# A change to a kernel

A Trainium2 kernel in raw Bass. Each change is traced through the code before it is run; then its result is given, and at the end why.

## The inputs

From the reference program:

~~~python
kernel_name = 'mk_conv_preact_d2_conv_nhwc1024_r4_ba72b6'
~~~

The reference program's inputs, by name, type and shape:

~~~text
x: float32 [8, 16, 16, 256]
L0_conv_w_qkv0: float32 [256, 768]
L0_conv_w_out0: float32 [256, 256]
L0_conv_w_qkv1: float32 [256, 768]
L0_conv_w_out1: float32 [256, 256]
L1_conv_Wq: float32 [256, 256]
L1_conv_bq: float32 [256]
L1_conv_Wk: float32 [256, 256]
L1_conv_bk: float32 [256]
L1_conv_Wv: float32 [256, 256]
L1_conv_bv: float32 [256]
L1_conv_Wo: float32 [256, 256]
L1_conv_bo: float32 [256]
L1_conv_sigma: float32 [1]
~~~

## The kernel

This version passes the check below. Parts that the changes do not touch are left out, as marked.

~~~python
import concourse.bass as bass
from concourse import mybir
from contextlib import ExitStack
FP32 = mybir.dt.float32
FP32R = mybir.dt.float32r
INT32 = mybir.dt.int32
ALU = mybir.AluOpType
ACT = mybir.ActivationFunctionType
AX = mybir.AxisListType
BATCHES, SIDE, DIM = 8, 16, 256
TOKENS = SIDE * SIDE
P = 128
TT = TOKENS // P
CC = DIM // P
# ... lines 15 to 35 left out
def build(nc, x, w_qkv0, w_out0, w_qkv1, w_out1, wq, bq, wk, bk, wv, bv, wo, bo, sigma, out):
    with ExitStack() as ctx:
        def sb(name, shape, dt=FP32):
            return ctx.enter_context(nc.sbuf_tensor(name, shape, dt))
        def sem(name):
            return ctx.enter_context(nc.semaphore(name))
# ... lines 42 to 92 left out
        rstd, nbias = [t[:, 0, :] for t in coef], [t[:, 1, :] for t in coef]
        xn = [sb(f"xn{k}", [P, CC, TOKENS]) for k in range(2)]
# ... lines 95 to 128 left out
        bank = [ctx.enter_context(nc.psum_tensor(f"bank{i}", [P, 512], FP32)) for i in range(8)]
        kv_bank = bank[2:4]
        qkv_bank = bank[4:6]
        ot_bank = [bank[3], bank[3]]
        y_bank, t_bank = bank[6], bank[7]
        last_y_bank, last_x_bank, last_t_bank = bank[2], [bank[3], bank[6]], [bank[4], bank[5]]
        late_s_bank, late_at_bank, late_pv_bank = [bank[0], bank[2]], bank[0], bank[5]
        last_s_bank, last_at_bank, last_pv_bank = [bank[3], bank[4]], [bank[2], bank[6]], [bank[7], bank[3]]
        o_last = o_even[:, :, :, :].rearrange("p h m a -> p (h m a)").rearrange("p (c n) -> p c n", c=CC)
        t_last, vp_last, at_last, y_last, x1b_last = x_in, x_res, q[:, 0, :, :], q[:, 1, :, :], k_v[:, 0, 0, :, :]
        attn_last, exp_col_last, log_col_last = wl1[:, 0, :, :], wl1[:, 1, :, :], wl1[:, 2, :, :]
        exp_row_last, log_row_last = wl1[:, 3, :, 0:P], wl1[:, 3, :, P:2 * P]
        t_late, vp_late, at_late = [wqkv_in[:, i // CC, i % CC, 0:2 * DIM].rearrange("p (c n) -> p c n", c=CC) for i in range(3)]
        proj_bank, q_bank = [bank[0], bank[2], bank[4], bank[5]], [bank[7], bank[0]]
        norm_bank = [bank[1], bank[6]]
        first_bank = [bank[0], bank[3]]
        fold_bank, values_fold_bank, first_q_bank = bank[7], bank[1], bank[7]
        xt_first = attn
        vp_banks, at_bank, pv_bank = [bank[6], bank[7]], bank[7], bank[1]
        x_loaded, x_half_loaded, stored = sem("x_loaded"), sem("x_half_loaded"), sem("stored")
        w_loaded = [sem(f"w_loaded{i}") for i in range(2)]
        qk_loaded, first_half_ready = sem("qk_loaded"), sem("first_half_ready")
        wout_loaded, l1_loaded, bias_loaded = sem("wout_loaded"), sem("l1_loaded"), sem("bias_loaded")
        iota_done, const_step, consts_ready = sem("iota_done"), sem("const_step"), sem("consts_ready")
        blank_ready = sem("blank_ready")
        head_ready = sem("head_ready")
        w_hi_done, w_split = sem("w_hi_done"), sem("w_split")
        fold_ready, fold_hi_done, fold_split = sem("fold_ready"), sem("fold_hi_done"), sem("fold_split")
        wot_ready, wot_done, bias_step = sem("wot_ready"), sem("wot_done"), sem("bias_step")
        r_split = sem("r_split")
        xt_ready = [sem(f"xt_ready{k}") for k in range(2)]
        norm_step = [sem(f"norm_step{k}") for k in range(2)]
        mv_cleared = sem("mv_cleared")
        var_ready = [sem(f"var_ready{k}") for k in range(2)]
# ... lines 163 to 168 stand in the diff
        kv_proj, kv_taken = sem("kv_proj"), sem("kv_taken")
        v_cleared, v_placed = sem("v_cleared"), [sem(f"v_placed{axis}") for axis in range(2)]
        q_proj, q_taken = sem("q_proj"), sem("q_taken")
        pe_waited = sem("pe_waited")
        kv_ready, o_ready = sem("kv_ready"), sem("o_ready")
        kv_masked, kv_masked_act = sem("kv_masked"), sem("kv_masked_act")
        o_even_done, o_done, ot_ready = sem("o_even_done"), sem("o_done"), sem("ot_ready")
        o_hi_done, o_lo_done = sem("o_hi_done"), sem("o_lo_done")
        y_ready, x1_ready, x1b_ready = sem("y_ready"), sem("x1_ready"), sem("x1b_ready")
        t_ready, t_hi_done, t_lo_done = sem("t_ready"), sem("t_hi_done"), sem("t_lo_done")
        row_done = sem("row_done")
        vp_ready, vp_hi_done, vp_lo_done = sem("vp_ready"), sem("vp_hi_done"), sem("vp_lo_done")
        s_ready, logits_done, max_ready = sem("s_ready"), sem("logits_done"), sem("max_ready")
        exp_done, sums_inverted = sem("exp_done"), sem("sums_inverted")
        soft_step, attn_ready = sem("soft_step"), sem("attn_ready")
        at_ready, at_hi_done, at_lo_done = sem("at_ready"), sem("at_hi_done"), sem("at_lo_done")
        pv_ready, out_ready = sem("pv_ready"), sem("out_ready")
        last_o_taken = sem("last_o_taken")
        late_t_taken, late_v_taken, late_at_taken = sem("late_t_taken"), sem("late_v_taken"), sem("late_at_taken")
        late_max, late_exp, late_inverse, half_stored = sem("late_max"), sem("late_exp"), sem("late_inverse"), sem("half_stored")
        x1_half, last_norm, last_hi, last_split = sem("x1_half"), sem("last_norm"), sem("last_hi"), sem("last_split")
        last_t_ready, last_t_taken, last_v_taken = sem("last_t_ready"), sem("last_t_taken"), sem("last_v_taken")
        last_logits, last_max, last_exp, last_inverse = sem("last_logits"), sem("last_max"), sem("last_exp"), sem("last_inverse")
        last_scaled, last_weights_ready = sem("last_scaled"), sem("last_weights_ready")
        last_at_ready, last_at_taken, last_pv_ready, last_y_ready = (sem("last_at_ready"), sem("last_at_taken"),
                                                                     sem("last_pv_ready"), sem("last_y_ready"))
        x_dram = x.rearrange("b h w d -> b (h w) d")
        out_dram = out.rearrange("b h w d -> b (h w) d")
        def by_axis(ap, axis):
            return ap.rearrange("p (h w) -> p w h", h=SIDE) if axis == 0 else ap.rearrange("p (h w) -> p h w", h=SIDE)
        LAST = BATCHES - 1
        block = ctx.enter_context(nc.Block())
# ... lines 201 to 257 left out
        def _(pool):
# ... lines 259 to 261 left out
            def turn(b):
# ... lines 263 to 265 left out
                for c in range(CC):
                    pool.tensor_tensor(xt_lo[:, c, :].rearrange("p (w h) -> p w h", w=SIDE), by_axis(xn[0][:, c, :], 0),
# ... lines 268 to 285 left out
            def add_bias(b):
                pool.wait_ge(x1_ready, b + 1)
                pool.wait_ge(out_ready, b)
                for t in range(TT):
                    last = pool.tensor_tensor(x1b[:, t, :], x1[:, t, :], bias_out[:, :], ALU.add)
# ... lines 291 to 299 left out
            def weights(b):
                pool.wait_ge(sums_inverted, b + 1)
                pool.tensor_tensor(attn[:, :, :], exp_col[:, :, :], inv_sum[:, 1, :].unsqueeze(2).broadcast_to([P, TT, TOKENS]), ALU.mult)
                pool.tensor_tensor(row_weights[:, :, :], exp_row[:, :, :], inv_sum[:, 0, :].unsqueeze(2).broadcast_to([P, TT, P]),
                                   ALU.mult).then_inc(soft_step, 1)
                pool.wait_ge(soft_step, b + 1)
                for t in range(TT):
                    own = attn[:, t, t * P:(t + 1) * P]
                    last = pool.tensor_tensor(own, row_weights[:, t, :], own, ALU.add)
                last.then_inc(attn_ready, 1)
            inverse_root(0, 1)
            turn(1)
            inverse_root(0, 2)
            inverse_root(1, 0)
            turn(2)
            pool.wait_ge(bias_step, 5)
            add_bias(0)
            with pool.Fori(1, LAST - 1) as b:
                batch(b, True)
            batch(LAST - 1, False)
            pool.wait_ge(x1_ready, BATCHES)
            for t in range(TT):
                last = pool.tensor_tensor(x1b_last[:, t, :], x1[:, t, :], bias_out[:, :], ALU.add)
            last.then_inc(x1b_ready, 1)
            inverse_root(1, LAST)
            for t in range(TT):
                pool.wait_ge(late_inverse, t + 1)
                pool.tensor_tensor(attn[:, t, :], exp_col[:, t, :], inv_sum[:, 1, t:t + 1].broadcast_to([P, TOKENS]), ALU.mult)
                pool.tensor_tensor(row_weights[:, t, :], exp_row[:, t, :], inv_sum[:, 0, t:t + 1].broadcast_to([P, P]), ALU.mult
                                   ).then_inc(soft_step, 1)
                pool.wait_ge(soft_step, LAST + t)
                own = attn[:, t, t * P:(t + 1) * P]
                last = pool.tensor_tensor(own, row_weights[:, t, :], own, ALU.add)
            last.then_inc(attn_ready, 1)
        @block.scalar
        def _(act):
            act.dma_start(x_in[:, 1, :], x_dram[0, P:TOKENS, :]).then_inc(x_half_loaded, 16)
            act.dma_start(wl1[:, 1, :, :], wk.rearrange("(c p) n -> p c n", p=P)).then_inc(qk_loaded, 16)
            for axis, w in ((1, w_qkv1), (0, w_qkv0)):
                act.dma_start(wqkv_in[:, axis, 1, :], w[P:DIM, :]).then_inc(w_loaded[axis], 16)
            act.dma_start(wl1[:, 2, :, :], wv.rearrange("(c p) n -> p c n", p=P)).then_inc(l1_loaded, 16)
            act.dma_start(wout_in[:, 1, :, :], w_out1.rearrange("(c p) n -> p c n", p=P)).then_inc(wout_loaded, 16)
            def normalise(k, b):
                act.wait_ge(coef_ready[k], b + 1)
# ... lines 344 to 350 stand in the diff
            def take_kv(b, i):
                axis, t = tile_of(i)
                src = proj_bank[i]
                act.wait_ge(kv_proj, TILES * b + i + 1)
                act.activation(k_v[:, axis, t, :, :].rearrange("p i d -> p (i d)"), src[:, :], ACT.Copy).then_inc(kv_taken, 1)
            def place_rest(b):
                act.wait_ge(kv_taken, TILES * (b + 1))
                for s in range(BY_SYNC, SEQS):
                    tokens = slice(s * SIDE, (s + 1) * SIDE)
                    act.dma_start(v_wide[tokens, 0, :, s % NEAR, :], k_v[tokens, 0, :, 1, :]).then_inc(v_placed[0], 16)
            def take_q(b, i, scale=1.0, bank=None):
                act.wait_ge(q_proj, 2 * b + i + 1)
                act.activation(q[:, 1 - i, :, :].rearrange("p c n -> p (c n)"), (bank or q_bank[i])[:, :], ACT.Copy, scale=scale).then_inc(q_taken, 1)
            def mask_kv(b, axis):
                act.wait_ge(kv_ready, 2 * b + 2 - axis)
                for head in range(FOUR // HEAD):
                    own = slice(head % 2 * HEAD, (head % 2 + 1) * HEAD)
                    last = act.activation(kv[axis][:, 1, :, :, :, head // 2, own].rearrange("p t c s e -> p (t c s) e"),
                                          kv_bank[1][:, :].rearrange("p (a e) -> p a e", e=PAIR)[:, :, own], ACT.Copy,
                                          scale=head_scale[:, head:head + 1])
                last.then_inc(kv_masked_act, 1)
            def take_even(b, axis):
                act.wait_ge(o_ready, 2 * b + 2 - axis)
                for r in range(HALVES):
                    src = qkv_bank[r][:, :].rearrange("p (m s a) -> p m s a", m=TT * CC, s=2)
                    act.activation(o_even[:, r, :, :], src[:, :, 0, :], ACT.Copy, scale=parity[:, 0:1]).then_inc(o_even_done, 1)
            def split_o(b, axis, banks=ot_bank):
                act.wait_ge(ot_ready, 2 * b + 2 - axis)
                for c in range(CC):
                    last = act.activation(by_axis(o_hi[:, axis, c, :], axis),
                                          banks[1 - axis][:, c * TOKENS:(c + 1) * TOKENS].rearrange("p (s i) -> p s i", s=SIDE), ACT.Copy)
                last.then_inc(o_hi_done, 1)
            def exponentials(b, t):
# ... lines 384 to 387 left out
                               accum_out=exp_sum[:, 1, t:t + 1]).then_inc(exp_done, 1)
            def split_attn(b, src=at_bank):
                act.wait_ge(at_ready, b + 1)
                act.activation(at_hi[:, :, :, :].rearrange("p j i q -> p (j i q)"), src[:, :], ACT.Copy).then_inc(at_hi_done, 1)
            def high_t(b):
                act.wait_ge(t_ready, b + 1)
                for c in range(CC):
                    last = act.activation(t_hi[:, c, :], t_bank[:, c * TOKENS:(c + 1) * TOKENS], ACT.Identity, bias=c1[:, c:c + 1])
                last.then_inc(t_hi_done, 1)
            def high_values(b, t):
                act.wait_ge(vp_ready, TT * b + t + 1)
                act.activation(vp_hi[:, t, :], vp_banks[t][:, 0:DIM], ACT.Copy).then_inc(vp_hi_done, 1)
            def attention(b):
                take_even(b, 1)
                high_t(b - 1)
                high_values(b - 1, 0)
                mask_kv(b, 0)
                high_values(b - 1, 1)
                take_even(b, 0)
                split_o(b, 1)
                take_kv(b + 1, 0)
                take_kv(b + 1, 1)
                split_o(b, 0)
                exponentials(b - 1, 0)
                exponentials(b - 1, 1)
                take_q(b + 1, 0)
            def project(b, far):
                if far:
                    normalise(0, b + 2)
                take_kv(b + 1, 2)
                take_kv(b + 1, 3)
                split_attn(b - 1)
                if not far:
                    place_rest(b + 1)
                take_q(b + 1, 1)
                normalise(1, b)
                mask_kv(b + 1, 1)
            def high_q(axis):
                act.wait_ge(w_loaded[axis], 32)
                act.activation(wqkv_hi[:, axis, :, 0:DIM], wqkv_in[:, axis, :, 0:DIM], ACT.Copy, scale=DIM ** -0.5)
            def high_kv(axis):
                act.activation(wqkv_hi[:, axis, :, DIM:3 * DIM], wqkv_in[:, axis, :, DIM:3 * DIM], ACT.Copy).then_inc(w_hi_done, 1)
            act.wait_ge(const_step, 1)
            act.activation(head_f[:, :], head_i[:, :], ACT.Copy).then_inc(head_ready, 1)
            def normalise_first():
                act.wait_ge(coef_ready[0], 1)
                act.activation(xn[0][:, 0, :], first_bank[0][:, 0:TOKENS], ACT.Identity,
                               bias=nbias[0][:, 0:1], scale=rstd[0][:, 0:1]).then_inc(xn_ready[0], 1)
            def place_first():
                act.wait_ge(v_cleared, 2)
                act.wait_ge(kv_taken, TT)
                for s in range(NEAR):
                    tokens = slice(s * SIDE, (s + 1) * SIDE)
                    act.dma_start(v_wide[tokens, 1, :, s % NEAR, :], k_v[tokens, 1, :, 1, :]).then_inc(v_placed[1], 16)
            def high_out():
                act.wait_ge(wout_loaded, 32)
                act.activation(wout_hi[:, :, :, :].rearrange("p a c n -> p (a c n)"),
                               wout_in[:, :, :, :].rearrange("p a c n -> p (a c n)"), ACT.Copy).then_inc(w_hi_done, 1)
            def high_fold(dst, step, src=y_bank):
                act.wait_ge(fold_ready, step)
                act.activation(dst[:, :, 0:DIM], src[:, :].rearrange("p (c n) -> p c n", c=CC), ACT.Copy).then_inc(fold_hi_done, 1)
            normalise_first()
            high_q(1)
            high_kv(1)
            high_q(0)
            high_kv(0)
            take_kv(0, 0)
            take_kv(0, 1)
            high_fold(g_hi, 1)
            place_first()
            take_kv(0, 2)
            take_kv(0, 3)
            act.wait_ge(kv_taken, TILES)
            for s in range(SEQS - FEW, SEQS):
                tokens = slice(s * SIDE, (s + 1) * SIDE)
                act.dma_start(v_wide[tokens, 0, :, s % NEAR, :], k_v[tokens, 0, :, 1, :]).then_inc(v_placed[0], 16)
            act.wait_ge(consts_ready, 2)
            take_q(0, 0, DIM ** -0.5, first_q_bank)
            mask_kv(0, 1)
            take_q(0, 1, DIM ** -0.5, first_q_bank)
            high_out()
            take_even(0, 1)
            mask_kv(0, 0)
            normalise(0, 1)
            take_even(0, 0)
            split_o(0, 1)
            take_kv(1, 0)
            take_q(1, 0)
            take_kv(1, 1)
            split_o(0, 0)
            take_kv(1, 2)
            normalise(0, 2)
            take_kv(1, 3)
            high_fold(wvo_hi, 3, values_fold_bank)
            mask_kv(1, 1)
            take_q(1, 1)
            normalise(1, 0)
            with act.Fori(1, LAST - 1) as b:
                attention(b)
                project(b, True)
            attention(LAST - 1)
            project(LAST - 1, False)
            take_even(LAST, 1)
            mask_kv(LAST, 0)
            split_o(LAST, 1, [bank[0], None])
            act.wait_ge(t_ready, LAST)
            for c in range(CC):
                last = act.activation(t_late[:, c, :], t_bank[:, c * TOKENS:(c + 1) * TOKENS], ACT.Identity, bias=c1[:, c:c + 1])
            last.then_inc(late_t_taken, 1)
            take_even(LAST, 0)
            act.wait_ge(ot_ready, 2 * BATCHES)
            act.activation(by_axis(o_last[:, 0, :], 0), bank[3][:, 0:TOKENS].rearrange("p (s i) -> p s i", s=SIDE), ACT.Copy
                           ).then_inc(last_o_taken, 1)
            for t in range(TT):
                act.wait_ge(vp_ready, TT * (LAST - 1) + t + 1)
                act.activation(vp_late[:, t, :], vp_banks[t][:, 0:DIM], ACT.Copy).then_inc(late_v_taken, 1)
            act.wait_ge(coef_ready[1], BATCHES)
            act.wait_ge(s_ready, TT * LAST)
            act.activation(xn[1][:, 0, :], last_x_bank[0][:, 0:TOKENS], ACT.Identity, bias=nbias[1][:, 0:1], scale=rstd[1][:, 0:1]
                           ).then_inc(last_norm, 1)
            act.wait_ge(last_norm, 1)
            act.activation(xn_hi[1][:, 0, :], xn[1][:, 0, :], ACT.Copy).then_inc(last_hi, 1)
            def late_exponentials(t):
                act.wait_ge(late_max, t + 1)
                act.activation(exp_row[:, t, :], log_row[:, t, :], ACT.Exp, bias=neg_max[:, 0, t:t + 1], accum_out=exp_sum[:, 0, t:t + 1])
                act.activation(exp_col[:, t, :], log_col[:, t, :], ACT.Exp, bias=neg_max[:, 1, t:t + 1], accum_out=exp_sum[:, 1, t:t + 1]
                               ).then_inc(late_exp, 1)
            def take_last_values(t):
                act.wait_ge(vp_ready, TT * LAST + t + 1)
                act.activation(vp_last[:, t, :], vp_banks[t][:, 0:DIM], ACT.Copy).then_inc(last_v_taken, 1)
            def last_exponentials(t):
                act.wait_ge(last_max, t + 1)
# ... lines 520 to 540 left out
        def _(dve):
# ... lines 542 to 560 left out
            def statistics(k, b, banks=None):
                banks = banks or [norm_bank[k]] * CC
                dve.wait_ge(xt_ready[k], b + 1)
                for c in range(CC):
                    last = dve.bn_stats(moments[k][:, c, :], banks[c][:, c * TOKENS:(c + 1) * TOKENS])
                last.then_inc(norm_step[k], 1)
                dve.wait_ge(norm_step[k], STEPS * b + 1)
                dve.memset(gate[:, :], 0.0)
                for c in range(CC):
                    last = dve.bn_aggr(mv[k][:, :, c], moments[k][:, c, :])
                last.then_inc(norm_step[k], 1)
            def group_variance(k, b):
                dve.wait_ge(norm_step[k], STEPS * b + 2)
                dve.transpose(turned_mv[k][:, 0:2, :], mv[k][:, :, :]).then_inc(norm_step[k], 1)
                dve.wait_ge(norm_step[k], STEPS * b + 3)
                dve.tensor_reduce(group_sum[k][:, :], turned_mv[k][:, 0, :].rearrange("p (g i) -> p g i", g=GROUPS), AX.X, ALU.add
                                  ).then_inc(norm_step[k], 1)
                dve.wait_ge(norm_step[k], STEPS * b + 4)
                dve.scalar_tensor_tensor(off_mean[k][:, :].rearrange("p (g i) -> p g i", g=GROUPS),
                                         group_sum[k][:, :].unsqueeze(2).broadcast_to([P, GROUPS, GROUP]), 1.0 / GROUP,
                                         turned_mv[k][:, 0, :].rearrange("p (g i) -> p g i", g=GROUPS), ALU.mult, ALU.subtract
                                         ).then_inc(norm_step[k], 1)
                dve.wait_ge(norm_step[k], STEPS * b + 5)
                dve.tensor_tensor(turned_mv[k][:, 2, :], off_mean[k][:, :], off_mean[k][:, :], ALU.mult).then_inc(norm_step[k], 1)
                dve.wait_ge(norm_step[k], STEPS * b + 6)
                dve.tensor_reduce(square_sum[k][:, :], turned_mv[k][:, 1:3, :].rearrange("p s (g i) -> p g s i", g=GROUPS), AX.XY, ALU.add
                                  ).then_inc(norm_step[k], 1)
                dve.wait_ge(norm_step[k], STEPS * b + 7)
                dve.tensor_scalar(var_eps[k][:, :], square_sum[k][:, :], 1.0 / GROUP, EPS, ALU.mult, ALU.add).then_inc(var_ready[k], 1)
            def coefficients(k, b):
                dve.wait_ge(rstd_ready[k], b + 1)
                dve.scalar_tensor_tensor(rstd_nbias[k][:, 1, :], group_sum[k][:, :], -1.0 / GROUP, rstd_nbias[k][:, 0, :], ALU.mult, ALU.mult
                                         ).then_inc(norm_step[k], 1)
# ... lines 594 to 601 stand in the diff
            def mask_kv(b, axis):
                dve.wait_ge(kv_ready, 2 * b + 2 - axis)
                for pair in range(2):
                    last = dve.tensor_tensor(kv[axis][:, 0, :, :, :, pair, :].rearrange("p t c s e -> p (t c s) e"),
                                             kv_bank[0][:, :].rearrange("p (a e) -> p a e", e=PAIR),
                                             block_mask[:, pair * PAIR:(pair + 1) * PAIR].unsqueeze(1).broadcast_to([P, TT * CC * NEAR, PAIR]),
                                             ALU.mult)
                last.then_inc(kv_masked, 1)
            def take_odd(b, axis):
                for r in range(HALVES):
                    dve.wait_ge(o_even_done, 4 * b + 2 * (1 - axis) + r + 1)
                    src = qkv_bank[r][:, :].rearrange("p (m s a) -> p m s a", m=TT * CC, s=2)
                    last = dve.scalar_tensor_tensor(
                        o_tok[:, axis, :, :].rearrange("p t (c h a) -> p (t c) h a", c=CC, h=HALVES)[:, :, r, :],
                        src[:, :, 1, :], parity[:, 1:2], o_even[:, r, :, :], ALU.mult, ALU.add)
                last.then_inc(o_done, 1)
            def split_o(b, axis, banks=ot_bank):
                dve.wait_ge(o_hi_done, 2 * b + 2 - axis)
                for c in range(CC):
                    last = dve.tensor_tensor(by_axis(o_lo[:, axis, c, :], axis),
                                             banks[1 - axis][:, c * TOKENS:(c + 1) * TOKENS].rearrange("p (s i) -> p s i", s=SIDE),
                                             by_axis(o_hi[:, axis, c, :].bitcast(FP32), axis), ALU.subtract)
                last.then_inc(o_lo_done, 1)
            def logits(b, t, s_bank):
                dve.wait_ge(row_done, TT * (b + 1))
                dve.wait_ge(s_ready, TT * (b + 1))
                dve.scalar_tensor_tensor(log_row[:, t, :], s_bank[:, t * TOKENS + t * P:t * TOKENS + (t + 1) * P],
                                         row_term[:, t:t + 1], row_mask[:, :], ALU.add, ALU.add)
                dve.scalar_tensor_tensor(log_col[:, t, :], s_bank[:, t * TOKENS:(t + 1) * TOKENS],
                                         row_term[:, t:t + 1], col_mask[:, t, :], ALU.add, ALU.add).then_inc(logits_done, 1)
            def maxima(b):
                dve.wait_ge(logits_done, TT * (b + 1))
                dve.tensor_reduce(neg_max[:, 0, :], log_row[:, :, :], AX.X, ALU.max, negate=True)
# ... lines 635 to 639 left out
            def final_sum(b, src=pv_bank):
# ... lines 641 to 643 left out
                dve.tensor_tensor(y_out[:, :, :].rearrange("p t d -> p (t d)"), src[:, :],
                                  x1b[:, :, :].rearrange("p t d -> p (t d)"), ALU.add).then_inc(out_ready, 1)
# ... lines 646 to 648 left out
            def low_t(b):
                dve.wait_ge(t_hi_done, b + 1)
                for c in range(CC):
                    last = dve.scalar_tensor_tensor(t_lo[:, c, :], t_bank[:, c * TOKENS:(c + 1) * TOKENS], c1[:, c:c + 1],
                                                    t_hi[:, c, :].bitcast(FP32), ALU.add, ALU.subtract)
                last.then_inc(t_lo_done, 1)
            def low_values(b, t):
                dve.wait_ge(vp_hi_done, TT * b + t + 1)
                dve.tensor_scalar(row_term[:, t:t + 1], vp_banks[t][:, DIM:DIM + 1], s0[:, :], None, ALU.add).then_inc(row_done, 1)
                dve.tensor_tensor(vp_lo[:, t, :], vp_banks[t][:, 0:DIM], vp_hi[:, t, :].bitcast(FP32), ALU.subtract
                                  ).then_inc(vp_lo_done, 1)
            def attention(b, far):
                take_odd(b, 1)
                low_t(b - 1)
                low_values(b - 1, 0)
                mask_kv(b, 0)
                low_values(b - 1, 1)
                logits(b - 1, 0, y_bank)
                logits(b - 1, 1, y_bank)
                take_odd(b, 0)
                split_o(b, 1)
                maxima(b - 1)
                if far:
                    statistics(0, b + 2)
                split_o(b, 0)
                if far:
                    group_variance(0, b + 2)
            def add_residual(b):
                dve.wait_ge(y_ready, b + 1)
                dve.wait_ge(res_loaded, 16 * (b + 1))
                dve.wait_ge(x1b_ready, b)
                dve.tensor_tensor(x1[:, :, :].rearrange("p t d -> p (t d)"), y_bank[:, :],
                                  x_res[:, :, :].rearrange("p t d -> p (t d)"), ALU.add).then_inc(x1_ready, 1)
            def project(b, far):
                invert_sums(b - 1)
                add_residual(b)
                if far:
                    coefficients(0, b + 2)
                statistics(1, b)
# ... lines 688 to 693 stand in the diff
                if far:
                    dve.wait_ge(q_proj, 2 * (b + 1) + 1)
                    split_xn(0, b + 2)
            def low_qkv(axis):
                dve.wait_ge(w_hi_done, 2 - axis)
                dve.scalar_tensor_tensor(wqkv_lo[:, axis, :, 0:DIM], wqkv_in[:, axis, :, 0:DIM], DIM ** -0.5,
                                         wqkv_hi[:, axis, :, 0:DIM].bitcast(FP32), ALU.mult, ALU.subtract)
                dve.tensor_tensor(wqkv_lo[:, axis, :, DIM:3 * DIM], wqkv_in[:, axis, :, DIM:3 * DIM],
                                  wqkv_hi[:, axis, :, DIM:3 * DIM].bitcast(FP32), ALU.subtract).then_inc(w_split, 1)
            def low_out():
                dve.wait_ge(w_hi_done, 3)
                dve.tensor_tensor(wout_lo[:, :, :, :].rearrange("p a c n -> p (a c n)"), wout_in[:, :, :, :].rearrange("p a c n -> p (a c n)"),
                                  wout_hi[:, :, :, :].rearrange("p a c n -> p (a c n)").bitcast(FP32), ALU.subtract).then_inc(w_split, 1)
            def low_fold(lo, hi, step, src=y_bank):
                dve.wait_ge(fold_hi_done, step)
                dve.tensor_tensor(lo[:, :, 0:DIM], src[:, :].rearrange("p (c n) -> p c n", c=CC),
                                  hi[:, :, 0:DIM].bitcast(FP32), ALU.subtract).then_inc(fold_split, 1)
            def take_wo():
                dve.wait_ge(wot_ready, 1)
                dve.tensor_copy(wo_t[:, :, :].rearrange("p c n -> p (c n)"), y_bank[:, :]).then_inc(wot_done, 1)
            def take_columns():
                dve.wait_ge(fold_ready, 2)
                const(dve.tensor_copy(r_col[:, :], fold_bank[:, DIM:DIM + CC]))
                dve.tensor_copy(c1[:, :], fold_bank[:, DIM + CC:DIM + 2 * CC]).then_inc(bias_step, 1)
                dve.tensor_copy(s0[:, :], fold_bank[:, DIM + 2 * CC:DIM + 2 * CC + 1]).then_inc(bias_step, 1)
                dve.tensor_tensor(bias_out[:, :], fold_bank[:, 0:DIM], bo_row[:, :], ALU.add).then_inc(bias_step, 1)
            def low_values_weights():
                dve.tensor_copy(wvo_hi[:, :, DIM:WIDE], r_col[:, :].unsqueeze(2).broadcast_to([P, CC, WIDE - DIM])).then_inc(r_split, 1)
                low_fold(wvo_lo, wvo_hi, 2, values_fold_bank)
                dve.wait_ge(r_split, 1)
                dve.tensor_tensor(wvo_lo[:, :, DIM:WIDE], r_col[:, :].unsqueeze(2).broadcast_to([P, CC, WIDE - DIM]),
                                  wvo_hi[:, :, DIM:WIDE].bitcast(FP32), ALU.subtract).then_inc(r_split, 1)
            def make_mask(i):
# ... lines 727 to 729 left out
                dve.tensor_tensor(dist, dist, dist, ALU.mult)
                const(dve.tensor_scalar(outside, ji[:, across, 0:width], same, -FAR, ALU.not_equal, ALU.mult))
                const(dve.scalar_tensor_tensor(mask, dist, neg_gw[:, :], outside, ALU.mult, ALU.add))
# ... lines 733 to 740 left out
            dve.tensor_scalar(parity[:, 0:1], parity[:, 1:2], -1.0, 1.0, ALU.mult, ALU.add).then_inc(consts_ready, 1)
            coefficients(0, 0)
            dve.wait_ge(coef_ready[0], 1)
            dve.tensor_scalar(xn[0][:, 1, :], first_bank[1][:, TOKENS:2 * TOKENS], rstd[0][:, 1:2], nbias[0][:, 1:2],
                              ALU.mult, ALU.add).then_inc(first_half_ready, 1)
            dve.wait_ge(first_half_ready, 1)
            dve.wait_ge(xn_ready[0], 1)
            for c in (1, 0):
                last = dve.tensor_copy(xt_first[:, c, :].rearrange("p (w h) -> p w h", w=SIDE), by_axis(xn[0][:, c, :], 0))
            last.then_inc(turned, 1)
            low_qkv(1)
            low_qkv(0)
            low_fold(g_lo, g_hi, 1)
            dve.wait_ge(bias_loaded, 5 * 16)
            dve.memset(scratch[:, 0, 0:P], 1.0).then_inc(bias_step, 1)
            dve.wait_ge(bias_step, 1)
            for c in range(CC):
                dve.tensor_scalar(bq_rep[:, c, :], scratch[:, 0, 0:P], bias_in[:, 0, c:c + 1], None, ALU.mult)
                last = dve.tensor_scalar(bv2_rep[:, c, :], scratch[:, 0, 0:P], bias_in[:, 2, c:c + 1], 2.0, ALU.mult, ALU.mult)
            last.then_inc(bias_step, 1)
            dve.wait_ge(bias_step, 2)
            const(dve.tensor_tensor(neg_gw[:, :], sig[:, :], sig[:, :], ALU.mult))
            const(dve.tensor_scalar(neg_gw[:, :], neg_gw[:, :], -2.0, None, ALU.mult))
            dve.reciprocal(neg_gw[:, :], neg_gw[:, :])
            for t in range(TT):
                last = dve.tensor_scalar(hcol[:, t:t + 1], pi[:, 1:2], float(t * SIDE // TT), None, ALU.add)
            const(last)
            masks = [(row_mask[:, :], P, 2, pi[:, 2:3], 1, pi[:, 1:2])]
            masks += [(col_mask[:, t, :], TOKENS, 1, hcol[:, t:t + 1], 2, pi[:, 2:3]) for t in range(TT)]
            make_mask(0)
            take_wo()
            make_mask(1)
            mask_kv(0, 1)
            statistics(0, 1)
            group_variance(0, 1)
            take_odd(0, 1)
            mask_kv(0, 0)
            coefficients(0, 1)
            split_xn(0, 1)
            take_odd(0, 0)
# ... lines 781 to 789 stand in the diff
            split_xn(0, 2)
            statistics(1, 0)
# ... lines 792 to 797 stand in the diff
            with dve.Fori(1, LAST - 1) as b:
                attention(b, True)
                project(b, True)
            attention(LAST - 1, False)
            project(LAST - 1, False)
            take_odd(LAST, 1)
            mask_kv(LAST, 0)
            split_o(LAST, 1, [bank[0], None])
            take_odd(LAST, 0)
            dve.wait_ge(ot_ready, 2 * BATCHES)
            dve.tensor_copy(by_axis(o_last[:, 1, :], 0), bank[4][:, TOKENS:2 * TOKENS].rearrange("p (s i) -> p s i", s=SIDE)
                            ).then_inc(last_o_taken, 1)
            def late_row_term(t):
                dve.wait_ge(late_v_taken, t + 1)
                dve.tensor_scalar(row_term[:, t:t + 1], vp_banks[t][:, DIM:DIM + 1], s0[:, :], None, ALU.add).then_inc(row_done, 1)
            def late_logits(t):
                dve.wait_ge(row_done, TT * (LAST - 1) + t + 1)
                dve.wait_ge(s_ready, TT * (LAST - 1) + t + 1)
                s_part = late_s_bank[t][:, t * TOKENS:(t + 1) * TOKENS]
                dve.scalar_tensor_tensor(log_row[:, t, :], s_part[:, t * P:(t + 1) * P], row_term[:, t:t + 1], row_mask[:, :], ALU.add, ALU.add)
                dve.scalar_tensor_tensor(log_col[:, t, :], s_part, row_term[:, t:t + 1], col_mask[:, t, :], ALU.add, ALU.add
                                         ).then_inc(logits_done, 1)
            def late_maxima(t):
                dve.wait_ge(logits_done, TT * (LAST - 1) + t + 1)
                dve.tensor_reduce(neg_max[:, 0, t:t + 1], log_row[:, t, :], AX.X, ALU.max, negate=True)
                dve.tensor_reduce(neg_max[:, 1, t:t + 1], log_col[:, t, :], AX.X, ALU.max, negate=True).then_inc(late_max, 1)
            def late_invert(t):
                dve.wait_ge(late_exp, t + 1)
                dve.reciprocal(inv_sum[:, :, t], exp_sum[:, :, t]).then_inc(late_inverse, 1)
            late_row_term(0)
            dve.wait_ge(y_ready, BATCHES)
            dve.wait_ge(res_loaded, 16 * BATCHES)
            dve.wait_ge(x1b_ready, LAST)
            for t, done in ((0, x1_half), (1, x1_ready)):
                dve.tensor_tensor(x1[:, t, :], last_y_bank[:, t * DIM:(t + 1) * DIM], x_res[:, t, :], ALU.add).then_inc(done, 1)
            statistics(1, LAST, last_x_bank)
# ... lines 834 to 840 stand in the diff
                              ALU.mult, ALU.add).then_inc(last_split, 1)
            dve.wait_ge(last_split, 1)
            dve.tensor_copy(xn_hi[1][:, 1, :], xn[1][:, 1, :]).then_inc(last_split, 1)
            dve.wait_ge(last_split, 2)
# ... lines 845 to 850 stand in the diff
            dve.wait_ge(last_t_ready, 2)
            dve.tensor_scalar(t_last[:, 1, :], last_t_bank[1][:, TOKENS:2 * TOKENS], c1[:, 1:2], None, ALU.add).then_inc(last_t_taken, 1)
            late_maxima(1)
            def last_logits_of(t):
                dve.wait_ge(last_v_taken, t + 1)
                dve.tensor_scalar(row_term[:, t:t + 1], vp_banks[t][:, DIM:DIM + 1], s0[:, :], None, ALU.add).then_inc(row_done, 1)
                dve.wait_ge(row_done, TT * LAST + t + 1)
                dve.wait_ge(s_ready, TT * LAST + t + 1)
                s_part = last_s_bank[t][:, 0:TOKENS]
                dve.scalar_tensor_tensor(log_row_last[:, t, :], s_part[:, t * P:(t + 1) * P], row_term[:, t:t + 1], row_mask[:, :],
                                         ALU.add, ALU.add).then_inc(last_logits, 1)
                dve.scalar_tensor_tensor(log_col_last[:, t, :], s_part, row_term[:, t:t + 1], col_mask[:, t, :],
                                         ALU.add, ALU.add).then_inc(last_logits, 1)
                dve.wait_ge(last_logits, 2 * t + 1)
                dve.tensor_reduce(neg_max_last[:, 0, t:t + 1], log_row_last[:, t, :], AX.X, ALU.max, negate=True)
                dve.wait_ge(last_logits, 2 * t + 2)
                dve.tensor_reduce(neg_max_last[:, 1, t:t + 1], log_col_last[:, t, :], AX.X, ALU.max, negate=True).then_inc(last_max, 1)
            last_logits_of(0)
            late_invert(1)
            last_logits_of(1)
            for t in range(TT):
                dve.wait_ge(last_exp, t + 1)
                dve.reciprocal(inv_sum_last[:, :, t], exp_sum_last[:, :, t]).then_inc(last_inverse, 1)
                dve.wait_ge(last_inverse, t + 1)
                dve.tensor_scalar(attn_last[:, t, :], exp_col_last[:, t, :], inv_sum_last[:, 1, t:t + 1], None, ALU.mult).then_inc(last_scaled, 1)
                dve.wait_ge(last_scaled, t + 1)
                own = attn_last[:, t, t * P:(t + 1) * P]
                dve.scalar_tensor_tensor(own, exp_row_last[:, t, :], inv_sum_last[:, 0, t:t + 1], own, ALU.mult, ALU.add
                                         ).then_inc(last_weights_ready, 1)
            def last_sum(t):
                dve.wait_ge(x1b_ready, BATCHES)
                dve.wait_ge(last_pv_ready, t + 1)
                dve.tensor_tensor(y_last[:, t, :], last_pv_bank[t][:, 0:DIM], x1b_last[:, t, :], ALU.add).then_inc(last_y_ready, 1)
# ... lines 884 to 887 left out
        def _(pe):
# ... lines 889 to 1028 left out
            def fold_values(m):
                pe.wait_ge(xn_ready[0], 3)
# ... lines 1031 to 1035 left out
            def transpose_x(b):
                pe.wait_ge(x_loaded, 16 * (b + 1))
                transpose_tokens(x_in, norm_bank[0]).then_inc(xt_ready[0], 1)
# ... lines 1039 to 1060 left out
            def transpose_x1(b):
                pe.wait_ge(x1_ready, b + 1)
                transpose_tokens(x1, norm_bank[1]).then_inc(xt_ready[1], 1)
            def project(b, far):
# ... lines 1065 to 1072 left out
                if far:
                    pe.wait_ge(xn_ready[0], b + 3)
# ... lines 1075 to 1091 left out
            def first_kv(i):
                axis, t = tile_of(i)
                x_first = xt_first if axis == 0 else xn[0]
                if i == 0:
                    pe.wait_ge(w_loaded[1], 32)
                    pe.wait_ge(xn_ready[0], 1)
# ... lines 1098 to 1103 left out
            def first_q(i):
                axis = 1 - i
                x_first = xt_first if axis == 0 else xn[0]
# ... lines 1107 to 1168 left out
            def plain_scores(t, t_plain, dst):
                for c in range(CC):
                    last = pe.matmul(dst, t_plain[:, c, t * P:(t + 1) * P], xn[1][:, c, :], start=(c == 0), stop=(c == CC - 1))
# ... lines 1172 to 1274 left out
~~~

## The check

Each version is built for the chip and then run in the instruction-level simulator with its race detector on. The run must end, and the outputs must be finite and agree with the reference within bounds. A version can fail by a data race, a semaphore race, a deadlock, NaN or inf, wrong values, a read of memory that it has not written, or a refusal by the build. The simulator fills memory that was never written with NaN and refuses most reads of bytes that still belong to an earlier tile.

## Change 1, to the kernel above

~~~diff
--- before.py
+++ after.py
@@ -163,6 +163,7 @@
         rstd_ready = [sem(f"rstd_ready{k}") for k in range(2)]
         coef_ready = [sem(f"coef_ready{k}") for k in range(2)]
         xn_ready = [sem(f"xn_ready{k}") for k in range(2)]
+        xn_second_half = sem("xn_second_half")
         xn_hi_done = [sem(f"xn_hi_done{k}") for k in range(2)]
         xn_split = [sem(f"xn_split{k}") for k in range(2)]
         res_loaded, turned = sem("res_loaded"), sem("turned")
@@ -344,7 +345,7 @@
                 act.wait_ge(xn_split[k], b - 1 if k == 0 else b)
                 if k == 0:
                     act.wait_ge(turned, b)
-                for c in range(CC):
+                for c in range(CC if k == 0 else 1):
                     last = act.activation(xn[k][:, c, :], norm_bank[k][:, c * TOKENS:(c + 1) * TOKENS], ACT.Identity,
                                           bias=nbias[k][:, c:c + 1], scale=rstd[k][:, c:c + 1])
                 last.then_inc(xn_ready[k], 1)
@@ -594,8 +595,14 @@
                 dve.wait_ge(norm_step[k], STEPS * b + STEPS)
                 dve.transpose(coef[k][:, :, :], rstd_nbias[k][:, :, :].unsqueeze(3).broadcast_to([P, 2, GROUPS, GROUP])
                               ).then_inc(coef_ready[k], 1)
+            def normalise_second_half(b):
+                dve.wait_ge(coef_ready[1], b + 1)
+                dve.tensor_scalar(xn[1][:, 1, :], norm_bank[1][:, TOKENS:2 * TOKENS], rstd[1][:, 1:2], nbias[1][:, 1:2],
+                                  ALU.mult, ALU.add).then_inc(xn_second_half, 1)
             def split_xn(k, b):
                 dve.wait_ge(xn_ready[k], b + 1)
+                if k == 1:
+                    dve.wait_ge(xn_second_half, b + 1)
                 dve.tensor_copy(xn_hi[k][:, :, :], xn[k][:, :, :]).then_inc(xn_hi_done[k], 1)
                 dve.wait_ge(xn_hi_done[k], b if k == 0 else b + 1)
                 dve.tensor_tensor(xn_lo[k][:, :, :], xn[k][:, :, :], xn_hi[k][:, :, :].bitcast(FP32), ALU.subtract).then_inc(xn_split[k], 1)
@@ -688,6 +695,7 @@
                 group_variance(1, b)
                 split_attn(b - 1)
                 coefficients(1, b)
+                normalise_second_half(b)
                 mask_kv(b + 1, 1)
                 split_xn(1, b)
                 final_sum(b - 1)
@@ -781,9 +789,9 @@
             take_columns()
             split_o(0, 1)
             low_out()
+            split_o(0, 0)
             statistics(0, 2)
             group_variance(0, 2)
-            split_o(0, 0)
             coefficients(0, 2)
             add_residual(0)
             dve.wait_ge(kv_proj, TILES + TT)
@@ -792,6 +800,7 @@
             group_variance(1, 0)
             make_mask(2)
             coefficients(1, 0)
+            normalise_second_half(0)
             low_values_weights()
             mask_kv(1, 1)
             split_xn(1, 0)
@@ -834,7 +843,6 @@
             group_variance(1, LAST)
             late_logits(0)
             coefficients(1, LAST)
-            late_maxima(0)
             dve.wait_ge(coef_ready[1], BATCHES)
             dve.wait_ge(s_ready, TT * LAST)
             dve.tensor_scalar(xn[1][:, 1, :], last_x_bank[1][:, TOKENS:2 * TOKENS], rstd[1][:, 1:2], nbias[1][:, 1:2],
@@ -845,6 +853,7 @@
             dve.tensor_tensor(xn_lo[1][:, 1, :], xn[1][:, 1, :], xn_hi[1][:, 1, :].bitcast(FP32), ALU.subtract).then_inc(last_split, 1)
             dve.wait_ge(last_hi, 1)
             dve.tensor_tensor(xn_lo[1][:, 0, :], xn[1][:, 0, :], xn_hi[1][:, 0, :].bitcast(FP32), ALU.subtract).then_inc(last_split, 1)
+            late_maxima(0)
             late_row_term(1)
             late_logits(1)
             late_invert(0)
~~~

### Trace

1. The hunks in order.
 - A new semaphore `xn_second_half`.
 - ACT `normalise(k, b)` loops over `range(CC if k == 0 else 1)`, so for k=1 it writes only `xn[1][:, 0, :]`, from `norm_bank[1]`.
 - DVE gets `normalise_second_half`, which reads `norm_bank[1][:, 256:512]` and writes `xn[1][:, 1, :]`. `split_xn(1, b)` gains a wait.
 - The helper is called in `project` and once before the loop.
 - `split_o(0, 0)` moves ahead of `statistics(0, 2)`.
 - `late_maxima(0)` moves behind the last split of `xn[1]`.

2. Counts of the new semaphore. The increments come from `normalise_second_half(0)` and from `project(b, ...)` for b=1..6. The waits in `split_xn(1, b)` ask b+1. At b=0 the count is 1, at b=3 it is 4, and at b=6 it is 7. Only DVE increments it, one at a time, and each wait follows its increment on the same queue. For b=LAST neither helper is used: `last_split` and `last_hi` serve there. This closes.

3. `xn_ready[1]` still gets one increment per `normalise(1, b)`: with the range of 1, `last` is the c=0 activation. Both halves are covered before `dve.tensor_copy(xn_hi[1]...)`: half 0 by `xn_ready[k] >= b + 1`, half 1 by `xn_second_half >= b + 1`. No unwritten or stale half is read.

4. Operands of the new instruction: one PSUM FP32 input, two `[P, 1]` FP32 scalars in SBUF, FP32 output in SBUF. The Trainium skill's PSUM page permits VectorE a single tensor input from PSUM. The scalars come from `coef[1]`, written by `dve.transpose(...).then_inc(coef_ready[k], 1)`, and `dve.wait_ge(coef_ready[1], b + 1)` orders that same-engine write. This closes.

5. Does the new write overtake an old reader of `xn[1][:, 1, :]`? The old DVE readers are the copy and the subtraction of `split_xn(1, b - 1)`. ACT waits for `xn_split[1] >= b`; DVE has no such wait, but `coef_ready[1] >= b + 1` is reached after a long chain of later DVE instructions with waits on `norm_step[1]`. PE also reads `xn[1]` in `plain_scores`, whose callers are left out. Its waits cannot be judged for the ordinary batches.

6. What does ACT do to the same bank meanwhile? `norm_bank = [bank[1], bank[6]]`, so both halves of `norm_bank[1]` lie in `bank[6]`: columns 0..255 and 256..511 of one `[P, 512]` FP32 tensor, which is 2048 bytes per partition, one bank.
 - ACT: `act.wait_ge(coef_ready[k], b + 1)`, then `act.wait_ge(xn_split[k], ... b)`, then the activation reading `bank[6][:, 0:256]`.
 - DVE: `dve.wait_ge(coef_ready[1], b + 1)`, then the tensor_scalar reading `bank[6][:, 256:512]`.

7. Is there an order between those two reads? At b=0, `coef_ready[1]` reaches 1 and releases both engines; ACT's `xn_split[1] >= 0` is already true. DVE waits for nothing of ACT before its read, since `xn_ready[1]` is awaited only in `split_xn`, afterwards. ACT waits for nothing that DVE raises after its read: `xn_second_half` is awaited only by DVE. At b=3, `coef_ready[1] >= 4` releases both, and `xn_split[1] >= 3` dates from the previous trip. At b=6 it is the same with 7 and 6. All 128 partitions are used by both, so every quadrant is shared.

8. Do disjoint columns and pure reads excuse this? The skill's PSUM page says that a ScalarE read beside a VectorE read of one bank and quadrant is a collision, disjoint columns included, and colliding readers mostly get wrong data. The printed code separates such pairs elsewhere: `first_bank = [bank[0], bank[3]]` for the first normalisation, `last_x_bank = [bank[3], bank[6]]` for the last, `kv_bank[0]` against `kv_bank[1]` in `mask_kv`. The new pair has no separate bank, so the suspicion stands. ACT arriving late from `take_q(b + 1, 1)` could space the reads by chance, but no semaphore does.

9. Moved `split_o(0, 0)`: it waits for `o_hi_done >= 2`, raised by ACT `split_o(0, 0)` before ACT's `normalise(0, 2)`. ACT reaches it through `take_kv(1, 0)`, `take_q(1, 0)` and `take_kv(1, 1)`, whose inputs rest on `split_xn(0, 1)`, issued earlier by DVE. No printed line makes these need `statistics(0, 2)`. PE's order is left out, so no cycle can be shown.

10. Moved `late_maxima(0)`: DVE now first waits for `last_hi >= 1`. ACT raises `last_hi` before `late_exponentials` is even defined, so ACT does not need `late_max` to get there. `neg_max` slot 0 is still written before the `late_invert(0)` wait on `late_exp >= 1`. This closes.

11. Weighing: semaphore counts, operand rules and the moved blocks hold on the printed lines. The unordered ACT and DVE reads of `bank[6]`, met first at batch 0 and repeated through batch 6, form a PSUM bank conflict that the race detector is expected to report. The remaining chance of a pass lies in the detector ignoring two reads or judging only actual overlap in time. The forecast is a data race.

Verdict before the run: it fails with a data race (chance of passing: 17 in 100).

### Result

The version failed with a data race.

~~~text
PsumBankConflict: PSUM bank conflict (core 0): Activation READ(bank6) and the earlier DVE READ(bank6) both use PSUM bank 6, partitions 0-31, and nothing orders them: the earlier instruction is DVE instruction #122 and engine Activation is only synchronized with DVE instructions through #121.
Prior Instruction I-808 : DVE TensorScalarPtr wait:S[coef_ready1]>=1 out=[dt.float32@xn1_set+256:[[512, 128], [1, 256]]] in=[dt.float32@bank6_set+256:[[512, 128], [1, 256]], dt.float32@coef1_set+1:[[64, 128], [1, 1]], dt.float32@coef1_set+33:[[64, 128], [1, 1]]] op0=AluOpType.mult reverse0=False op1=AluOpType.add reverse1=False apply_transpose=False is_tensor_scalar_addr=False is_scalar_tensor_tensor=False is_tensor_tensor_scan=False negate_second_output=False  update:S[xn_second_half]++1
Current Instruction I-383 : ACT Activation wait:S[xn_split1]>=0 out=[dt.float32@xn1_set:[[512, 128], [1, 256]]] in=[dt.float32@bank6_set:[[512, 128], [1, 256]], dt.float32@coef1_set+32:[[64, 128], [1, 1]], dt.float32@coef1_set:[[64, 128], [1, 1]], 0] func=ActivationFunctionType.Identity  update:S[xn_ready1]++1
~~~

## Trying a fix

Steps 6 and 7 found it: I-808 is DVE's `bank6_set+256` read, I-383 ACT's `bank6_set` read at batch 0; Activation is synchronized only through DVE #121, not #122. ACT must await `xn_second_half`: DVE already raises it without needing ACT's half first.

~~~diff
--- before.py
+++ after.py
@@ -346,4 +346,6 @@
                 if k == 0:
                     act.wait_ge(turned, b)
+                else:
+                    act.wait_ge(xn_second_half, b + 1)
                 for c in range(CC if k == 0 else 1):
                     last = act.activation(xn[k][:, c, :], norm_bank[k][:, c * TOKENS:(c + 1) * TOKENS], ACT.Identity,
~~~

ACT now reads `bank[6]` after DVE's read for batches 0 through 6. DVE raises `xn_second_half` right after `coefficients(1, b)`, awaiting only `coef_ready[1]`, which ACT awaits too, so no cycle arises. `logits(b - 1, ...)` has awaited `s_ready` before DVE overwrites `xn[1]`, which likely covers PE's old score reads. The left-out PE order, beside the moved `late_maxima(0)` and `split_o(0, 0)`, is the remaining risk; a pass is likely. Chance of passing: 88 in 100.

The patched version passed the check.

The run confirms that the added wait cures the fault in the simulator; the patched version was not run on a chip. ACT's half now follows DVE's, so the overlap of the two reads is given up. "ACT must await" is too strong: DVE could instead read behind its `xn_ready[1]` wait in `split_xn`. Cover for PE's readers was guessed from left-out lines. Neither moved block was tested alone.

## Why change 1 failed

The deciding rule is on the Trainium skill's PSUM page: two engines may not access one bank and quadrant at once, even for reads of disjoint columns. Before the change, ACT alone normalised both halves, and `coef_ready[1]` placed its reads after DVE's `statistics`.

A chip would be exposed too: by that page, overlapping reads raise `PSUM_COLLISION` and mostly return wrong data. Whether they overlap in time was not run.

The trace in hindsight. The forecast was right, and steps 6 to 8 decided it. The counts of step 2 hold: increments at b=0 and b=1 to 6 give 7.

Step 5 left PE's readers of `xn[1]` open, and step 9 left PE's order open; its remark that the inputs of `take_kv` rest on `split_xn(0, 1)` leaned on left-out PE lines. The patched version keeps DVE's write to `xn[1][:, 1, :]` and both moved blocks, so neither doubt fails in the simulator. The failing run alone does not settle them.

To carry over. When half of a PSUM read is moved to another engine, check whether both halves lie in one bank and share a 32-partition quadrant; if they do, a semaphore must order the two reads, even at disjoint columns, and a shared release such as `coef_ready[1]` does not.
